# Moving the layer-norm scale-and-shift of both layers from GpSimd to the ScalarEngine, with a third hook block and carried-over hooks

A Trainium2 kernel in raw Bass, reviewed for correctness before it was run.

## The reference

~~~python
import numpy as np
import jax
import jax.numpy as jnp
def _softmax(x, axis=-1):
    return jax.nn.softmax(x, axis=axis)
def _gelu(x):
    return jax.nn.gelu(x, approximate=True)
def _silu(x):
    return jax.nn.silu(x)
def _sigmoid(x):
    return jax.nn.sigmoid(x)
def _layernorm(x, axis=-1, eps=1e-5):
    m = jnp.mean(x, axis=axis, keepdims=True)
    v = jnp.var(x, axis=axis, keepdims=True)
    return (x - m) / jnp.sqrt(v + eps)
def _scatter_add(tgt, idx, src, axis=0):
    return tgt.at[idx].add(src)
def _segment_sum(src, seg, n):
    return jax.ops.segment_sum(src, seg, n)
kernel_name = 'mk_adj_resnorm_d2_adj_128_ea44a4'
def setup_inputs(seed: int = 0):
    np.random.seed(seed)
    _w = jnp.asarray
    def _rec_inputs():
        import jax
        import jax.numpy as jnp
        _gk = jax.random.key(seed)
        x = -0.000929 + 1 * jax.random.normal(jax.random.fold_in(_gk, 1), (8192, 128), jnp.float32)
        _w = (1.0 + jnp.arange(8192, dtype=jnp.float32)) ** -0.5
        _w = _w / _w.mean()
        _pij = jnp.clip(0.000976562 * _w[:, None] * _w[None, :], 0.0, 1.0)
        _a = jax.random.uniform(jax.random.fold_in(_gk, 2), (8192, 8192)) < _pij
        _a = jnp.logical_or(_a, jnp.swapaxes(_a, -1, -2))
        _a = jnp.logical_or(_a, jnp.eye(8192, dtype=bool))
        _af = _a.astype(jnp.float32)
        _af = _af * jax.random.uniform(jax.random.fold_in(_gk, 3), (8192, 8192), jnp.float32, 0.05, 5.41998)
        adj = _af
        return x, adj
    x, adj = _rec_inputs()
    def _L0_gnn_setup():
        import jax, jax.numpy as jnp
        import numpy as np
        IN_F, OUT_F = (128, 128)
        R, LEV, N = (2, 2, 8192)
        JD = (R - 1) * LEV + 1
        key = jax.random.key(seed)
        ks = jax.random.split(key, 7)
        x = jax.random.normal(ks[0], (N, IN_F), dtype=jnp.float32)
        d_list = jax.random.uniform(ks[1], (JD, N), dtype=jnp.float32)
        U = jax.random.normal(ks[2], (N, N), dtype=jnp.float32)
        Vt = jax.random.normal(ks[3], (N, N), dtype=jnp.float32)
        bound = float(np.sqrt(6.0 / (IN_F + OUT_F)))
        weight = jax.random.uniform(ks[4], (IN_F, OUT_F), dtype=jnp.float32, minval=-bound, maxval=bound)
        filt = jax.random.uniform(ks[5], (JD, N), dtype=jnp.float32, minval=0.9, maxval=1.1)
        bias = jnp.zeros((OUT_F,), dtype=jnp.float32)
        return {'x': x, 'd_list': d_list, 'U': U, 'Vt': Vt, 'weight': weight, 'filt': filt, 'bias': bias}
    _L0_gnn_all = _L0_gnn_setup()
    _L0_gnn_in = {k: v for k, v in _L0_gnn_all.items() if k in ('d_list', 'weight', 'filt', 'bias', )}
    del _L0_gnn_all
    def _L1_gnn_setup():
        import jax, jax.numpy as jnp
        import numpy as np
        N, E, D = (8192, 8192, 128)
        key = jax.random.key(seed)
        k1, k2 = jax.random.split(key)
        X = jax.random.normal(k1, (N, D), dtype=jnp.float32)
        H = jax.random.uniform(k2, (N, E), dtype=jnp.float32)
        return {'X': X, 'H': H}
    _L1_gnn_all = _L1_gnn_setup()
    _L1_gnn_in = {k: v for k, v in _L1_gnn_all.items() if k in ()}
    del _L1_gnn_all
    return {
        "x": x,
        "adj": adj,
        "L0_gnn_d_list": _L0_gnn_in["d_list"],
        "L0_gnn_weight": _L0_gnn_in["weight"],
        "L0_gnn_filt": _L0_gnn_in["filt"],
        "L0_gnn_bias": _L0_gnn_in["bias"],
    }
def reference(x, adj, L0_gnn_d_list, L0_gnn_weight, L0_gnn_filt, L0_gnn_bias):
    import jax
    import jax.numpy as jnp
    def _L0_gnn_ref(x, d_list, U, Vt, weight, filt, bias):
        import jax, jax.numpy as jnp
        import numpy as np
        IN_F, OUT_F = (128, 128)
        R, LEV, N = (2, 2, 8192)
        JD = (R - 1) * LEV + 1
        xw = x @ weight
        Vxw = Vt @ xw
        scale = jnp.sum(d_list * filt * d_list, axis=0)
        out = U @ (scale[:, None] * Vxw)
        return out + bias
    def _L1_gnn_ref(X, H):
        import jax, jax.numpy as jnp
        import numpy as np
        N, E, D = (8192, 8192, 128)
        msg = jnp.matmul(H.T, X)
        inv_deg = 1.0 / H.sum(axis=0)
        inv_deg = jnp.where(jnp.isinf(inv_deg), 0.0, inv_deg)
        return msg * inv_deg[:, None]
    x = _layernorm(x + _L0_gnn_ref(x, L0_gnn_d_list, adj, adj, L0_gnn_weight, L0_gnn_filt, L0_gnn_bias), axis=-1)
    x = _layernorm(x + _L1_gnn_ref(x, adj), axis=-1)
    return x
_drawn_inputs = setup_inputs
def setup_inputs(seed=0):
    import zlib
    import numpy as np
    out = dict(_drawn_inputs(seed))
    spreads = {'L0_gnn_bias': (0.0, 0.1)}
    factors = {}
    for name, (base, spread) in spreads.items():
        noise = np.random.default_rng([zlib.crc32(name.encode()), seed]).standard_normal(out[name].shape)
        drawn = base * np.exp(spread * noise) if base else spread * noise
        out[name] = jnp.asarray(drawn.astype(out[name].dtype))
    for name, factor in factors.items():
        out[name] = (out[name] * factor).astype(out[name].dtype)
    return out
~~~

## The kernel before

This version passed the check below.

~~~python
from contextlib import ExitStack
import concourse.bass as bass
from concourse import mybir
F32 = mybir.dt.float32
F32R = mybir.dt.float32r
BF16 = mybir.dt.bfloat16
U32 = mybir.dt.uint32
ALU = mybir.AluOpType
ACT = mybir.ActivationFunctionType
AX = mybir.AxisListType
P = 128
CHUNK = 1024
BANK = 512
HALVES = CHUNK // BANK
TILES = CHUNK // P
PAIR = 1
UNITS = TILES // PAIR
UNIT = PAIR * CHUNK
HALF = UNITS // 2
QUARTER = UNITS // 4
LO_RING = UNITS // 2
EPS = 1e-5
LARGEST_WITHOUT_INVERSE = 2.0 ** -128
def build(nc, x, A, AT, d, filt, weight, bias, out):
    N = x.shape[0]
    NC = N // CHUNK
    T = N // P
    NR = d.shape[1]
    assert NC % 2 == 0 and NC >= 6
    A_units = A.rearrange("(j u two p) i -> j u p two i", u=UNITS, two=PAIR, p=P)
    AT_units = AT.rearrange("(j u two p) i -> j u p two i", u=UNITS, two=PAIR, p=P)
    x_chunks = x.rearrange("(c t p) f -> c p t f", t=TILES, p=P)
    out_chunks = out.rearrange("(c t p) f -> c p t f", t=TILES, p=P)
    def first_block3(I):
        return NC * NC + NC * (NC + 1) // 2 + NC * I
    with ExitStack() as ctx:
        def sb(name, shape, dt=F32):
            return ctx.enter_context(nc.sbuf_tensor(name, shape, dt))
        def sem(name):
            return ctx.enter_context(nc.semaphore(name))
        features = sb("features", [P, 2, N])
        partial = sb("partial", [P, N])
        raw = sb("raw", [P, UNITS, UNIT])
        assert N >= UNITS * UNIT
        slots = [raw[:, :, :], partial[:, 0:UNITS * UNIT].rearrange("p (u n) -> p u n", u=UNITS)]
        hi = sb("hi", [P, UNITS, UNIT], F32R)
        lo = sb("lo", [P, LO_RING, UNIT], F32R)
        HB = TILES // 2 * P
        w_hi = sb("w_hi", [P, 2, 2, HB], F32R)
        w_lo = sb("w_lo", [P, 2, 2, HB], F32R)
        turn = sb("turn", [P, CHUNK])
        rows = sb("rows", [P, TILES, P])
        deg_parts = sb("deg_parts", [P, NC, T])
        inv_deg = sb("inv_deg", [P, T])
        no_inv = sb("no_inv", [P, T], U32)
        zero_col = sb("zero_col", [P, T])
        ones = sb("ones", [P, T])
        abs_deg = sb("abs_deg", [P, T])
        d_sb = sb("d_sb", [P, NR, T])
        filt_sb = sb("filt_sb", [P, NR, T])
        scale = sb("scale", [P, T])
        w_sb = sb("w_sb", [P, P])
        bias_sb = sb("bias_sb", [P, 1])
        ident = sb("ident", [P, P])
        zeros = sb("zeros", [P, BANK], BF16)
        stats = sb("stats", [P, TILES, 6])
        mean2 = sb("mean2", [P, TILES])
        spread = sb("spread", [P, TILES])
        var4 = sb("var4", [P, TILES])
        rstd = sb("rstd", [P, TILES])
        half_rstd = sb("half_rstd", [P, TILES])
        minus_half = sb("minus_half", [P, TILES])
        shift = sb("shift", [P, TILES])
        main = [ctx.enter_context(nc.psum_tensor(f"main{p}", [P, HALVES, BANK], F32)) for p in range(2)]
        side = [ctx.enter_context(nc.psum_tensor(f"side{p}", [P, HALVES, BANK], F32)) for p in range(2)]
        main.append(side[0])
        x_loaded = [sem(f"x_loaded{c}") for c in range(NC)]
        small_loaded = sem("small_loaded")
        w_loaded = sem("w_loaded")
        consts_ready = sem("consts_ready")
        CONSTS = 6
        x_turned = sem("x_turned")
        x_turn_ready = sem("x_turn_ready")
        xw_summed = sem("xw_summed")
        xw_ready = sem("xw_ready")
        side_zeroed = sem("side_zeroed")
        scale_step = sem("scale_step")
        raw_loaded = [[sem(f"raw_loaded{s}_{u}") for u in range(UNITS)] for s in range(2)]
        hi_ready = sem("hi_ready")
        lo_ready = sem("lo_ready")
        unit_done = sem("unit_done")
        w_hi_ready = sem("w_hi_ready")
        w_lo_ready = sem("w_lo_ready")
        turn_ready = sem("turn_ready")
        turned = sem("turned")
        released = sem("released")
        stored = sem("stored")
        rows_free = sem("rows_free")
        residual_added = sem("residual_added")
        stats_ready = sem("stats_ready")
        factor_step = sem("factor_step")
        norm_ready = sem("norm_ready")
        scaled = sem("scaled")
        normed = sem("normed")
        deg_step = sem("deg_step")
        block = ctx.enter_context(nc.Block())
        x_turned_bank = side[1][:, :, :].rearrange("p h n -> p (h n)")
        xw_bank = main[1][:, :, :].rearrange("p h n -> p (h n)")
        XW_AHEAD = 2
        def walk(eng, work, epilogue, xw=None):
            def chunk1(I):
                par, B = I % 2, NC * I
                def single(J, B, hooks={}):
                    work(1, I, J, B, par, False, hooks)
                def dual(J, B):
                    work(1, I, J, B, par, True, {})
                lead = 3 if I == 1 else 1
                for k in range(lead):
                    single(I + k, B + k, epilogue(1, I - 1, I - 1, 1 - par, B)[0] if k == 0 else {})
                pairs = min(NC - I - lead, I)
                with eng.Fori(0, pairs) as k:
                    dual(k, B + lead + 2 * k)
                    single(I + lead + k, B + lead + 1 + 2 * k)
                if I + lead + pairs < NC:
                    with eng.Fori(I + lead + pairs, NC) as J:
                        single(J, B - I + pairs + J)
                if pairs < I:
                    with eng.Fori(pairs, I) as J:
                        dual(J, B + NC - I + J)
            def last_chunk1():
                B = NC * (NC - 1)
                work(1, NC - 1, NC - 1, B, 1, False, epilogue(1, NC - 2, NC - 2, 0, B)[0])
                work(1, NC - 1, 0, B + 1, 1, True, {})
                work(1, NC - 1, 1, B + 2, 1, True, {})
                def three(k):
                    work(1, NC - 1, 2 + k, B + 3 + 3 * k, 1, True, {})
                    work(2, 0, k, B + 4 + 3 * k, 0, False, {})
                    work(2, 1, 1 + k, B + 5 + 3 * k, 2, False, {})
                three(0)
                with eng.Fori(1, NC - 3) as k:
                    three(k)
                return B + 3 * (NC - 2)
            for J in range(NC):
                work(1, 0, J, J, 0, False, xw(J) if xw else {})
            for I in range(1, NC - 1):
                chunk1(I)
            B = last_chunk1()
            kind, chunk, left = 1, NC - 1, 1
            for I in range(NC):
                acc = 2 if I == 1 else I % 2
                hooks = epilogue(kind, chunk, NC + I - 1, left, B)
                first_J = I + (NC - 3 if I < 2 else 0)
                peeled = min(NC - first_J, 2)
                for k in range(peeled):
                    work(2, I, first_J + k, B + k, acc, False, hooks[k])
                if first_J + peeled < NC:
                    with eng.Fori(first_J + peeled, NC) as J:
                        work(2, I, J, B - first_J + J, acc, False, {})
                B += NC - first_J
                kind, chunk, left = 2, I, acc
            def chunk3(I, par, kind):
                B = first_block3(I)
                hooks = epilogue(kind, I - 1 if kind == 3 else NC - 1, 2 * NC + I - 1, 1 - par, B)
                def pair(k, even_hooks, odd_hooks):
                    n, F = NC // 2 * I + k, first_block3(0)
                    even, odd = (0, F + n + 1, 2), (1, n - 1, 2)
                    if isinstance(n, int) and n < 2:
                        even = (0, F + 2 * n, 1)
                        odd = (0, F + 1, 1) if n == 0 else (1, 0, 0)
                    work(3, I, 2 * k, B + 2 * k, par, False, even_hooks, even)
                    work(3, I, 2 * k + 1, B + 2 * k + 1, par, False, odd_hooks, odd)
                pair(0, hooks[0], hooks[1])
                pair(1, hooks[2], {})
                with eng.Fori(2, NC // 2) as k:
                    pair(k, {}, {})
            chunk3(0, 0, 2)
            with eng.Fori(0, NC // 2 - 1) as q:
                chunk3(2 * q + 1, 1, 3)
                chunk3(2 * q + 2, 0, 3)
            chunk3(NC - 1, 1, 3)
            for hooks in epilogue(3, NC - 1, 3 * NC - 1, 1, first_block3(NC)):
                for hook in hooks.values():
                    hook()
        def is_first(B):
            return isinstance(B, int) and B == 0
        def run_hook(hooks, u):
            if (u + 1) % QUARTER == 0 and u // QUARTER in hooks:
                hooks[u // QUARTER]()
        def operands(phase, dual):
            return slice(0, 2) if dual else slice(1, 2) if phase == 2 else slice(0, 1)
        @block.sync
        def _(sp):
            sp.dma_start(w_sb[:, :], weight).then_inc(w_loaded, 16)
            def load_x(c):
                sp.dma_start(partial[:, c * CHUNK:(c + 1) * CHUNK].rearrange("p (t f) -> p t f", f=P),
                             x_chunks[c]).then_inc(x_loaded[c], 16)
            for c in range(XW_AHEAD):
                load_x(c)
            def load(phase, I, J, B, acc, dual, hooks, slot=None):
                which, used, back = slot or (0, B, 1)
                units = A_units if phase == 3 else AT_units
                for u in range(UNITS):
                    if is_first(used) and which == 1:
                        sp.wait_ge(released, NC + ((u + 1) * UNIT - 1) // CHUNK + 2)
                    elif not is_first(B):
                        sp.wait_ge(lo_ready, UNITS * (B - back) + u + 1)
                    sp.dma_start(slots[which][:, u, :].rearrange("p (two i) -> p two i", two=PAIR),
                                 units[J, u, :, :, bass.ds(I * CHUNK, CHUNK)]).then_inc(raw_loaded[which][u], 16)
                    run_hook(hooks, u)
            walk(sp, load, lambda *chunk: ({}, {}, {}),
                 lambda J: {3: lambda: load_x(J + XW_AHEAD)} if J + XW_AHEAD < NC else {})
        @block.gpsimd
        def _(pool):
            pool.memset(ident[:, :], 0.0).then_inc(consts_ready, 1)
            pool.wait_ge(consts_ready, 1)
            pool.affine_select(out=ident[:, :], in_=ident[:, :], compare_op=ALU.not_equal, fill=1.0,
                               base=0, pattern=[[-1, P]], channel_multiplier=1).then_inc(consts_ready, 1)
            pool.memset(zeros[:, :], 0.0).then_inc(consts_ready, 1)
            pool.memset(zero_col[:, :], 0.0).then_inc(consts_ready, 1)
            pool.memset(minus_half[:, :], -0.5).then_inc(consts_ready, 1)
            pool.memset(ones[:, :], 1.0).then_inc(consts_ready, 1)
            pool.wait_ge(consts_ready, CONSTS)
            def norm_factors(chunks):
                even, odd = stats[:, :, 0:3], stats[:, :, 3:6]
                step = 5 * chunks
                pool.wait_ge(stats_ready, 2 * chunks + 2)
                pool.tensor_tensor(var4[:, :], even[:, :, 2], odd[:, :, 2], ALU.add)
                pool.tensor_tensor(mean2[:, :], even[:, :, 1], odd[:, :, 1], ALU.add)
                pool.tensor_tensor(spread[:, :], even[:, :, 1], odd[:, :, 1], ALU.subtract).then_inc(factor_step, 1)
                pool.wait_ge(factor_step, step + 1)
                pool.tensor_tensor(spread[:, :], spread[:, :], spread[:, :], ALU.mult)
                pool.tensor_scalar(var4[:, :], var4[:, :], 4.0 / P, 4.0 * EPS, ALU.mult, ALU.add).then_inc(factor_step, 1)
                pool.wait_ge(factor_step, step + 2)
                pool.tensor_tensor(var4[:, :], var4[:, :], spread[:, :], ALU.add).then_inc(factor_step, 1)
                pool.wait_ge(factor_step, step + 3)
                pool.tensor_tensor(half_rstd[:, :], var4[:, :], minus_half[:, :], ALU.pow).then_inc(factor_step, 1)
                pool.wait_ge(factor_step, step + 4)
                pool.tensor_tensor(mean2[:, :], mean2[:, :], half_rstd[:, :], ALU.mult)
                pool.tensor_tensor(rstd[:, :], half_rstd[:, :], half_rstd[:, :], ALU.add).then_inc(factor_step, 1)
                pool.wait_ge(factor_step, step + 5)
                pool.tensor_tensor(shift[:, :], zero_col[:, 0:TILES], mean2[:, :], ALU.subtract).then_inc(norm_ready, 1)
            def norm(chunks, to):
                norm_factors(chunks)
                per_row = lambda column: column[:, :].unsqueeze(2).to_broadcast([P, TILES, P])
                pool.wait_ge(norm_ready, 2 * chunks + 1)
                pool.tensor_tensor(rows[:, :, :], rows[:, :, :], per_row(rstd), ALU.mult).then_inc(norm_ready, 1)
                pool.wait_ge(norm_ready, 2 * chunks + 2)
                pool.tensor_tensor(to, rows[:, :, :], per_row(shift), ALU.add).then_inc(normed, 1)
            with pool.Fori(0, NC) as c:
                norm(c, features[:, 0, bass.ds(c * CHUNK, CHUNK)].rearrange("p (t f) -> p t f", f=P))
            pool.wait_ge(normed, NC)
            pool.sem_inc(rows_free, 1)
            with pool.Fori(0, NC) as c:
                norm(c + NC, rows[:, :, :])
                pool.wait_ge(normed, c + NC + 1)
                pool.dma_start(out_chunks[c], rows[:, :, :]).then_inc(stored, 16)
                pool.wait_ge(stored, 16 * c + 16)
                pool.sem_inc(rows_free, 1)
        @block.scalar
        def _(act):
            def split_features(phase, I, J, B, dual, half):
                ops = operands(phase, dual)
                if not is_first(B):
                    act.wait_ge(unit_done, UNITS * B - UNITS + HALF * (half + 1))
                if dual:
                    act.wait_ge(scaled, J + 1)
                elif phase == 1:
                    act.wait_ge(xw_ready, J + 1 if is_first(I) else NC)
                elif phase == 2:
                    act.wait_ge(scaled, J + 1)
                else:
                    act.wait_ge(normed, J + 1)
                act.activation(w_hi[:, half, ops, :],
                               features[:, ops, bass.ds(J * CHUNK + half * HB, HB)], ACT.Copy).then_inc(w_hi_ready, 1)
            def split(phase, I, J, B, acc, dual, hooks, slot=None):
                which, used, _ = slot or (0, B, 1)
                for u in range(UNITS):
                    act.wait_ge(raw_loaded[which][u], 16 * used + 16)
                    if not is_first(B):
                        act.wait_ge(unit_done, UNITS * B - UNITS + u + 1)
                    if phase == 1:
                        for k in range(PAIR):
                            part = slice(k * CHUNK, (k + 1) * CHUNK)
                            at = bass.ds(J * TILES + PAIR * u + k, 1)
                            done = act.activation(hi[:, u, part], slots[which][:, u, part], ACT.Copy,
                                                  accum_out=deg_parts[:, I, at])
                        done.then_inc(hi_ready, 1)
                    else:
                        act.activation(hi[:, u, :], slots[which][:, u, :], ACT.Copy).then_inc(hi_ready, 1)
                    if u % HALF == 0:
                        split_features(phase, I, J, B, dual, u // HALF)
                    run_hook(hooks, u)
            def epilogue(kind, chunk, m, acc, done):
                def copy_out():
                    act.wait_ge(unit_done, UNITS * done)
                    summed = main[acc][:, :, :].rearrange("p h n -> p (h n)")
                    if kind == 1:
                        act.activation(rows[:, :, :], side[acc][:, :, :].rearrange("p h (t f) -> p (h t) f", f=P), ACT.Copy)
                    if kind == 2:
                        act.wait_ge(small_loaded, 48)
                        act.activation(turn[:, :], summed, ACT.Identity, bias=bias_sb[:, :]).then_inc(turn_ready, 1)
                    else:
                        act.activation(turn[:, :], summed, ACT.Copy).then_inc(turn_ready, 1)
                return {2: copy_out}, {}, {}
            act.dma_start(d_sb[:, :, :], d).then_inc(small_loaded, 16)
            act.dma_start(filt_sb[:, :, :], filt).then_inc(small_loaded, 16)
            act.dma_start(bias_sb[:, :], bias).then_inc(small_loaded, 16)
            def copy_turned(c):
                act.wait_ge(x_turned, c + 1)
                act.activation(turn[:, :], x_turned_bank, ACT.Copy).then_inc(x_turn_ready, 1)
            def copy_product(c):
                act.wait_ge(xw_summed, c + 1)
                act.activation(features[:, 0, c * CHUNK:(c + 1) * CHUNK], xw_bank, ACT.Copy).then_inc(xw_ready, 1)
                if c == NC - 1:
                    act.wait_ge(xw_ready, NC)
                    act.sem_inc(released, 1)
            def copy_xw(J):
                c = J + XW_AHEAD - 1
                if J == 0:
                    return {0: lambda: copy_turned(1), 3: lambda: copy_product(1)}
                return {1: lambda: copy_turned(c), 3: lambda: copy_product(c)} if c < NC else {}
            copy_turned(0)
            copy_product(0)
            act.wait_ge(side_zeroed, 1)
            walk(act, split, epilogue, copy_xw)
        @block.vector
        def _(dve):
            def split_features(phase, J, B, dual, half):
                ops = operands(phase, dual)
                dve.wait_ge(w_hi_ready, 2 * B + half + 1)
                dve.tensor_tensor(w_lo[:, half, ops, :],
                                  features[:, ops, bass.ds(J * CHUNK + half * HB, HB)],
                                  w_hi[:, half, ops, :].bitcast(F32), ALU.subtract).then_inc(w_lo_ready, 1)
            def split(phase, I, J, B, acc, dual, hooks, slot=None):
                which, used, _ = slot or (0, B, 1)
                for u in range(UNITS):
                    if u % HALF == 0:
                        split_features(phase, J, B, dual, u // HALF)
                    dve.wait_ge(hi_ready, UNITS * B + u + 1)
                    if not (is_first(B) and u < LO_RING):
                        dve.wait_ge(unit_done, UNITS * B + u + 1 - LO_RING)
                    dve.tensor_tensor(lo[:, u % LO_RING, :], slots[which][:, u, :], hi[:, u, :].bitcast(F32),
                                      ALU.subtract).then_inc(lo_ready, 1)
                    run_hook(hooks, u)
            def invert_degrees():
                deg = inv_deg[:, :]
                dve.tensor_reduce(deg, deg_parts[:, :, :].rearrange("p c t -> p t c"), AX.X,
                                  ALU.add).then_inc(deg_step, 1)
                dve.wait_ge(deg_step, 1)
                dve.scalar_tensor_tensor(out=abs_deg[:, :], in0=deg, scalar=-1.0, in1=deg, op0=ALU.mult,
                                         op1=ALU.max).then_inc(deg_step, 1)
                dve.wait_ge(deg_step, 2)
                dve.tensor_scalar(no_inv[:, :], abs_deg[:, :], LARGEST_WITHOUT_INVERSE, None,
                                  ALU.is_le).then_inc(deg_step, 1)
                dve.wait_ge(deg_step, 3)
                dve.copy_predicated(deg, no_inv[:, :], ones[:, :]).then_inc(deg_step, 1)
                dve.wait_ge(deg_step, 4)
                dve.reciprocal(inv_deg[:, :], deg).then_inc(deg_step, 1)
                dve.wait_ge(deg_step, 5)
                dve.copy_predicated(inv_deg[:, :], no_inv[:, :], zero_col[:, :]).then_inc(deg_step, 1)
                dve.wait_ge(deg_step, 6)
            def epilogue(kind, chunk, m, acc, done):
                def turned_rows(banks):
                    return banks[acc][:, :, :].rearrange("p h (t f) -> p (h t) f", f=P)
                tiles = bass.ds(chunk * TILES, TILES)
                columns = bass.ds(chunk * CHUNK, CHUNK)
                def per_row(column):
                    return column[:, tiles].unsqueeze(2).to_broadcast([P, TILES, P])
                def keep_rows():
                    dve.wait_ge(turned, m + 1)
                    dve.tensor_tensor(features[:, 1, columns].rearrange("p (t f) -> p t f", f=P),
                                      turned_rows(main), per_row(scale), ALU.mult).then_inc(scaled, 1)
                    kept = partial[:, columns].rearrange("p (t f) -> p t f", f=P)
                    dve.tensor_tensor(kept, turned_rows(side), kept, ALU.add).then_inc(released, 1)
                def add_up():
                    dve.wait_ge(turned, m + 1)
                    if kind == 2:
                        if chunk:
                            dve.wait_ge(normed, chunk)
                        dve.tensor_tensor(rows[:, :, :], turned_rows(main),
                                          partial[:, columns].rearrange("p (t f) -> p t f", f=P),
                                          ALU.add).then_inc(released, 1)
                    else:
                        dve.wait_ge(rows_free, chunk + 1)
                        dve.tensor_tensor(rows[:, :, :], turned_rows(main), per_row(inv_deg), ALU.mult)\
                           .then_inc(released, 1)
                def add_residual():
                    dve.wait_ge(released, m + 2)
                    dve.tensor_tensor(rows[:, :, :], rows[:, :, :],
                                      features[:, 0, columns].rearrange("p (t f) -> p t f", f=P),
                                      ALU.add).then_inc(residual_added, 1)
                def statistics(tiles):
                    if kind == 2:
                        dve.wait_ge(released, m + 2)
                    else:
                        dve.wait_ge(residual_added, chunk + 1)
                    for t in tiles:
                        done = dve.bn_stats(stats[:, t, :], rows[:, t, :])
                    done.then_inc(stats_ready, 1)
                first_half = lambda: statistics(range(TILES // 2))
                last_half = lambda: statistics(range(TILES // 2, TILES))
                if kind == 1:
                    return {3: keep_rows}, {}, {}
                if kind == 3:
                    return {3: add_up}, {1: add_residual, 3: first_half}, {1: last_half}
                if chunk == NC - 2:
                    return {3: lambda: (add_up(), first_half(), last_half())}, {}, {}
                return {3: add_up}, {0: first_half, 1: last_half}, {3: invert_degrees} if m == 2 * NC - 1 else {}
            dve.memset(side[0][:, :, :], 0.0).then_inc(side_zeroed, 1)
            dve.wait_ge(small_loaded, 48)
            dve.tensor_tensor(filt_sb[:, :, :], d_sb[:, :, :], filt_sb[:, :, :], ALU.mult).then_inc(scale_step, 1)
            dve.wait_ge(scale_step, 1)
            dve.tensor_tensor(filt_sb[:, :, :], filt_sb[:, :, :], d_sb[:, :, :], ALU.mult).then_inc(scale_step, 1)
            dve.wait_ge(scale_step, 2)
            dve.tensor_tensor(scale[:, :], filt_sb[:, 0, :], filt_sb[:, 1, :], ALU.add).then_inc(scale_step, 1)
            for r in range(2, NR):
                dve.wait_ge(scale_step, r + 1)
                dve.tensor_tensor(scale[:, :], scale[:, :], filt_sb[:, r, :], ALU.add).then_inc(scale_step, 1)
            dve.wait_ge(scale_step, NR + 1)
            dve.wait_ge(consts_ready, CONSTS)
            walk(dve, split, epilogue)
        @block.tensor
        def _(pe):
            def multiply(phase, J, B, acc, dual, hooks, first):
                into = (main[acc], side[acc] if dual else None)
                for u in range(UNITS):
                    half, base = u // HALF, (u % HALF) * PAIR * P
                    weights = [[w[:, half, op, base + k * P:base + (k + 1) * P] for k in range(PAIR)]
                               for w in (w_hi, w_lo) for op in range(2)]
                    start = first and u == 0
                    def add(tile, w, start):
                        for n, op in enumerate((0, 1) if dual else (1,) if phase == 2 else (0,)):
                            for k in range(PAIR):
                                for b in range(HALVES):
                                    done = pe.matmul(into[n][:, b, :], weights[2 * w + op][k],
                                                     tile[:, k * CHUNK + b * BANK:k * CHUNK + (b + 1) * BANK],
                                                     start=start and k == 0, stop=False, skip_group_check=True)
                        return done
                    if u % HALF == 0:
                        pe.wait_ge(w_lo_ready, 2 * B + half + 1)
                    pe.wait_ge(hi_ready, UNITS * B + u + 1)
                    add(hi[:, u, :], 0, start)
                    add(hi[:, u, :], 1, False)
                    pe.wait_ge(lo_ready, UNITS * B + u + 1)
                    add(lo[:, u % LO_RING, :], 0, False).then_inc(unit_done, 1)
                    run_hook(hooks, u)
            def work(phase, I, J, B, acc, dual, hooks, slot=None):
                first = isinstance(J, int) and J == (0 if phase == 3 else I)
                if first:
                    n = NC * (phase - 1) + (0 if phase == 2 and I == 1 else I)
                    if not is_first(n):
                        pe.wait_ge(released, n)
                    if phase == 1 and not (isinstance(I, int) and I == 0):
                        for b in range(HALVES):
                            pe.matmul(side[acc][:, b, :], zeros[:, 0:P], zeros[:, :], start=True, stop=False,
                                      skip_group_check=True)
                multiply(phase, J, B, acc, dual, hooks, first)
            def epilogue(kind, chunk, m, acc, done):
                def transpose():
                    pe.wait_ge(turn_ready, m + 1)
                    pairs = ((side, rows[:, :, :].rearrange("p t f -> p (t f)")),) if kind == 1 else ()
                    for banks, source in (*pairs, (main, turn[:, :])):
                        for h in range(HALVES):
                            for t in range(BANK // P):
                                done = pe.transpose(banks[acc][:, h, t * P:(t + 1) * P],
                                                    source[:, h * BANK + t * P:h * BANK + (t + 1) * P], ident[:, :])
                    done.then_inc(turned, 1)
                return {1: transpose}, {}, {}
            def turn_x(c):
                pe.wait_ge(x_loaded[c], 16)
                if c:
                    pe.wait_ge(x_turn_ready, c)
                for t in range(TILES):
                    at = slice(t * P, (t + 1) * P)
                    done = pe.transpose(x_turned_bank[:, at], partial[:, c * CHUNK + t * P:c * CHUNK + (t + 1) * P],
                                        ident[:, :])
                done.then_inc(x_turned, 1)
            def multiply_x(c):
                pe.wait_ge(x_turn_ready, c + 1)
                if c:
                    pe.wait_ge(xw_ready, c)
                for t in range(TILES):
                    at = slice(t * P, (t + 1) * P)
                    done = pe.matmul(xw_bank[:, at], turn[:, at], w_sb[:, :], start=True, stop=True,
                                     skip_group_check=True)
                done.then_inc(xw_summed, 1)
            def multiply_xw(J):
                c = J + XW_AHEAD
                if J == 0:
                    return {0: lambda: multiply_x(1), 2: lambda: turn_x(2), 3: lambda: multiply_x(2)}
                return {1: lambda: turn_x(c), 3: lambda: multiply_x(c)} if c < NC else {}
            pe.wait_ge(consts_ready, CONSTS)
            pe.wait_ge(w_loaded, 16)
            turn_x(0)
            multiply_x(0)
            turn_x(1)
            walk(pe, work, epilogue, multiply_xw)
def kernel(x, adj, L0_gnn_d_list, L0_gnn_weight, L0_gnn_filt, L0_gnn_bias):
    import numpy as np
    import concourse.bacc as bacc
    from concourse.bass_utils import run_bass_kernel_spmd
    def by_row_tile(a):
        a = np.asarray(a)
        return np.ascontiguousarray(a.reshape(a.shape[0], -1, P).transpose(2, 0, 1))
    x, adj, bias = np.asarray(x), np.asarray(adj), np.asarray(L0_gnn_bias)
    arrays = {
        "x": np.ascontiguousarray(x),
        "A": np.ascontiguousarray(adj),
        "AT": np.ascontiguousarray(adj.T),
        "d": by_row_tile(L0_gnn_d_list),
        "filt": by_row_tile(L0_gnn_filt),
        "weight": np.ascontiguousarray(np.asarray(L0_gnn_weight)),
        "bias": np.ascontiguousarray(bias.reshape(P, 1)),
    }
    nc = bacc.Bacc("TRN2", target_bir_lowering=False, num_devices=1)
    args = [nc.dram_tensor(name, a.shape, F32, kind="ExternalInput").ap() for name, a in arrays.items()]
    out = nc.dram_tensor("out", x.shape, F32, kind="ExternalOutput").ap()
    build(nc, *args, out)
    r = run_bass_kernel_spmd(nc, [arrays], core_ids=[0])
    return r.results[0]["out"]
~~~

## The change

GpSimd used to make two full passes over `rows` for each chunk to apply the layer norm. It now computes only the small per-row factors, and the ScalarEngine applies `rstd * row + shift` with one Identity activation per row tile, using per-partition scale and bias. The work is issued as two halves inside the third block after each chunk boundary, so that it interleaves with the splitting of the adjacency tiles. Where a chunk of the second product has fewer than three blocks, the remaining hooks are carried into the first block of the next chunk.

~~~diff
--- before.py
+++ after.py
@@ -145,21 +145,24 @@
             for I in range(1, NC - 1):
                 chunk1(I)
             B = last_chunk1()
             kind, chunk, left = 1, NC - 1, 1
+            late = {}
             for I in range(NC):
                 acc = 2 if I == 1 else I % 2
                 hooks = epilogue(kind, chunk, NC + I - 1, left, B)
                 first_J = I + (NC - 3 if I < 2 else 0)
-                peeled = min(NC - first_J, 2)
+                peeled = min(NC - first_J, 3)
+                left_over = {u: hook for group in hooks[peeled:3] for u, hook in group.items()}
                 for k in range(peeled):
-                    work(2, I, first_J + k, B + k, acc, False, hooks[k])
+                    work(2, I, first_J + k, B + k, acc, False, {**late, **hooks[k]})
+                    late = {}
                 if first_J + peeled < NC:
                     with eng.Fori(first_J + peeled, NC) as J:
                         work(2, I, J, B - first_J + J, acc, False, {})
                 B += NC - first_J
-                kind, chunk, left = 2, I, acc
-            def chunk3(I, par, kind):
+                kind, chunk, left, late = 2, I, acc, left_over
+            def chunk3(I, par, kind, late={}):
                 B = first_block3(I)
                 hooks = epilogue(kind, I - 1 if kind == 3 else NC - 1, 2 * NC + I - 1, 1 - par, B)
                 def pair(k, even_hooks, odd_hooks):
                     n, F = NC // 2 * I + k, first_block3(0)
@@ -168,13 +171,13 @@
                         even = (0, F + 2 * n, 1)
                         odd = (0, F + 1, 1) if n == 0 else (1, 0, 0)
                     work(3, I, 2 * k, B + 2 * k, par, False, even_hooks, even)
                     work(3, I, 2 * k + 1, B + 2 * k + 1, par, False, odd_hooks, odd)
-                pair(0, hooks[0], hooks[1])
+                pair(0, {**late, **hooks[0]}, hooks[1])
                 pair(1, hooks[2], {})
                 with eng.Fori(2, NC // 2) as k:
                     pair(k, {}, {})
-            chunk3(0, 0, 2)
+            chunk3(0, 0, 2, late)
             with eng.Fori(0, NC // 2 - 1) as q:
                 chunk3(2 * q + 1, 1, 3)
                 chunk3(2 * q + 2, 0, 3)
             chunk3(NC - 1, 1, 3)
@@ -238,22 +241,15 @@
                 pool.tensor_tensor(mean2[:, :], mean2[:, :], half_rstd[:, :], ALU.mult)
                 pool.tensor_tensor(rstd[:, :], half_rstd[:, :], half_rstd[:, :], ALU.add).then_inc(factor_step, 1)
                 pool.wait_ge(factor_step, step + 5)
                 pool.tensor_tensor(shift[:, :], zero_col[:, 0:TILES], mean2[:, :], ALU.subtract).then_inc(norm_ready, 1)
-            def norm(chunks, to):
-                norm_factors(chunks)
-                per_row = lambda column: column[:, :].unsqueeze(2).to_broadcast([P, TILES, P])
-                pool.wait_ge(norm_ready, 2 * chunks + 1)
-                pool.tensor_tensor(rows[:, :, :], rows[:, :, :], per_row(rstd), ALU.mult).then_inc(norm_ready, 1)
-                pool.wait_ge(norm_ready, 2 * chunks + 2)
-                pool.tensor_tensor(to, rows[:, :, :], per_row(shift), ALU.add).then_inc(normed, 1)
             with pool.Fori(0, NC) as c:
-                norm(c, features[:, 0, bass.ds(c * CHUNK, CHUNK)].rearrange("p (t f) -> p t f", f=P))
-            pool.wait_ge(normed, NC)
+                norm_factors(c)
+            pool.wait_ge(normed, 2 * NC)
             pool.sem_inc(rows_free, 1)
             with pool.Fori(0, NC) as c:
-                norm(c + NC, rows[:, :, :])
-                pool.wait_ge(normed, c + NC + 1)
+                norm_factors(c + NC)
+                pool.wait_ge(normed, 2 * (c + NC) + 2)
                 pool.dma_start(out_chunks[c], rows[:, :, :]).then_inc(stored, 16)
                 pool.wait_ge(stored, 16 * c + 16)
                 pool.sem_inc(rows_free, 1)
         @block.scalar
@@ -268,9 +264,9 @@
                     act.wait_ge(xw_ready, J + 1 if is_first(I) else NC)
                 elif phase == 2:
                     act.wait_ge(scaled, J + 1)
                 else:
-                    act.wait_ge(normed, J + 1)
+                    act.wait_ge(normed, 2 * J + 2)
                 act.activation(w_hi[:, half, ops, :],
                                features[:, ops, bass.ds(J * CHUNK + half * HB, HB)], ACT.Copy).then_inc(w_hi_ready, 1)
             def split(phase, I, J, B, acc, dual, hooks, slot=None):
                 which, used, _ = slot or (0, B, 1)
@@ -300,9 +296,18 @@
                         act.wait_ge(small_loaded, 48)
                         act.activation(turn[:, :], summed, ACT.Identity, bias=bias_sb[:, :]).then_inc(turn_ready, 1)
                     else:
                         act.activation(turn[:, :], summed, ACT.Copy).then_inc(turn_ready, 1)
-                return {2: copy_out}, {}, {}
+                def norm_rows(tiles):
+                    act.wait_ge(norm_ready, m - NC + 1)
+                    for t in tiles:
+                        to = features[:, 0, bass.ds(chunk * CHUNK + t * P, P)] if kind == 2 else rows[:, t, :]
+                        done = act.activation(to, rows[:, t, :], ACT.Identity, bias=shift[:, t:t + 1],
+                                              scale=rstd[:, t:t + 1])
+                    done.then_inc(normed, 1)
+                norm = {} if kind == 1 else {0: lambda: norm_rows(range(TILES // 2)),
+                                             1: lambda: norm_rows(range(TILES // 2, TILES))}
+                return {2: copy_out}, {}, norm
             act.dma_start(d_sb[:, :, :], d).then_inc(small_loaded, 16)
             act.dma_start(filt_sb[:, :, :], filt).then_inc(small_loaded, 16)
             act.dma_start(bias_sb[:, :], bias).then_inc(small_loaded, 16)
             def copy_turned(c):
@@ -375,9 +380,9 @@
                 def add_up():
                     dve.wait_ge(turned, m + 1)
                     if kind == 2:
                         if chunk:
-                            dve.wait_ge(normed, chunk)
+                            dve.wait_ge(normed, 2 * chunk)
                         dve.tensor_tensor(rows[:, :, :], turned_rows(main),
                                           partial[:, columns].rearrange("p (t f) -> p t f", f=P),
                                           ALU.add).then_inc(released, 1)
                     else:
~~~

## The check

The check is the build for the chip, then a run in the instruction-level simulator with its race detector on. The run must end, and the outputs must be finite and agree with the reference within bounds. The ways it can end:

A. it passes
B. a data race: two accesses to the same memory (SBUF, PSUM or DRAM) that nothing orders, a PSUM bank conflict among them
C. a semaphore race: a wait that different increments can meet, or an increment or clear that is not ordered with a wait and can change what the wait sees
D. deadlock or hang: instructions wait on each other for ever, whether the build finds the cycle, the simulator stops, or the run times out
E. NaN or inf turns up in an output or on the way
F. wrong values: finite, but they differ from the reference by more than the check allows
G. a read of memory that was never written or still holds another tile's data, or an access out of bounds
H. the build refuses the kernel: no space, an operand or instruction that the hardware rules do not allow, or a check of the builder such as low-precision accumulation
I. the chip stops the program with an error

## The review, before the run

**Semaphore counts.** `norm_ready` now rises once per chunk. ScalarE waits for `m - NC + 1`. For kind 2, m = 8 + chunk gives chunk + 1; for kind 3, m = 16 + chunk gives chunk + 9. Both match GpSimd's order. `normed` rises twice per chunk, and its waits (`2 * chunk`, `2 * J + 2`, `2 * NC`, `2 * (c + NC) + 2`) agree with that. Each of these semaphores has one incrementing engine, so no semaphore race appears.

**`rstd`, `shift`, `stats`.** GpSimd overwrites `rstd` and `shift` for chunk c+1 only after `stats_ready` reaches 2c+4. VectorE raises that after `add_up`, which waited for `normed` of chunk c. In phase 3 the order comes from `rows_free` and GpSimd's own wait on `normed`. Safe.

**`rows` and `features`.** ScalarE reads `rows` after `norm_ready`, hence after `bn_stats`. The next `add_up` waits for `normed` or `rows_free`. The write to `features[:, 0]` follows all phase 1 reads, because the statistics come later in VectorE's program. Phase 3 reads wait for `2 * J + 2`. Safe.

**Carried hooks.** I=1 and I=6 have two blocks and I=7 has one. ScalarE's late keys {0, 1} do not collide with `{2: copy_out}`. VectorE and PE carry nothing that matters. Chunk 6 is normalised in block J=0 of `chunk3(0)` and chunk 7 in block J=2, both before their features are read. The third peeled block has J different from I, so PE's `first` is unaffected.

**Build.** Identity with `[P, 1]` scale and bias is an ordinary activation, and the slices are in bounds.

**Hook positions, kind 2.** VectorE takes both halves of the statistics in block 1, after u=1 and u=3 (chunk 6: at the end of block 0). ScalarE's norm comes in block 2 or in the next chunk's first block. ScalarE has then already issued every `hi` unit VectorE needs to reach the statistics, so the wait can be met.

**Hook positions, kind 3.** VectorE's table is unchanged: `{3: add_up}, {1: add_residual, 3: first_half}, {1: last_half}`. `last_half` therefore runs in block 2, quarter 1. With `QUARTER` = 2, `run_hook` fires it after u=3. ScalarE's `norm` is also in block 2, and its key 0 fires after u=1.

With numbers, for `chunk3(1)` (chunk 0 of the second layer):
- B = 64 + 36 + 8 = 108, so block J=2 is block 110.
- ScalarE issues `hi` units 0 and 1, bringing `hi_ready` to 882. It then stops at `act.wait_ge(norm_ready, m - NC + 1)` with m = 16, so it waits for 9. `norm_ready` is 8.
- GpSimd gives the ninth increment after `pool.wait_ge(stats_ready, 2 * chunks + 2)` with chunks = 8, so it waits for 18. Sixteen came from phase 2 and one from `first_half`, which makes 17.
- VectorE would give the eighteenth in `last_half`, after its u=3. At u=2 it stops at `dve.wait_ge(hi_ready, UNITS * B + u + 1)`, which is 883.
- Only ScalarE's unit 2 can raise `hi_ready` to 883, and that unit stands behind its hook.

ScalarE waits for GpSimd, GpSimd for VectorE, and VectorE for ScalarE. No other code increments these semaphores. PE stops on `hi_ready` 883 as well, and SP stops once `lo_ready` no longer rises. The timing of the engines does not matter, because the cycle lies in program order.

Before the change ScalarE had no hook in block 2, so VectorE reached u=3 freely. Moving `last_half` ahead of ScalarE's wait, or norm to a later quarter or block, would break the cycle.

**Numerics.** `rstd * row + shift` is the same fp32 formula in a fused form. Harmless.

**Least trusted place:** ScalarE's `0: lambda: norm_rows(...)` in the same block as VectorE's kind 3 `{1: last_half}`.

A 3%, B 2%, C 1%, D 91%, E 0.5%, F 1%, G 0.5%, H 1%, I 0%.

Forecast: D.

## The result

The version deadlocked.

~~~text
DeadlockException: Deadlock detected!
simulate(): machine quiescent with 24 timeline(s) still parked — deadlock:
  core 0 I-11771: parked on SemWait { wait: SyncWait { sync_type: semaphore, id: 133, ant_name: Some("hi_ready"), wait_mode: sem_ge_reg, wait_value: None, wait_reg: Some("DVE_tmp_11767") }, receive_overhead_ns: 11 }
  core 0 I-19388: parked on DeviceAcquire { device: Engine { engine: PE, component: WAIT_STAGE }, role: OTHER, parts: DeviceParts { mask: 65535, mode: 0 } }
  core 0 I-19388: parked on SemWait { wait: SyncWait { sync_type: semaphore, id: 133, ant_name: Some("hi_ready"), wait_mode: sem_ge_reg, wait_value: None, wait_reg: Some("PE_tmp_19385") }, receive_overhead_ns: 29 }
  core 0 I-19389: parked on DeviceAcquire { device: Engine { engine: PE, component: WAIT_STAGE }, role: OTHER, parts: DeviceParts { mask: 65535, mode: 0 } }
  core 0 I-19390: parked on DeviceAcquire { device: Engine { engine: PE, component: WAIT_STAGE }, role: OTHER, parts: DeviceParts { mask: 65535, mode: 0 } }
  core 0 I-19391: parked on DeviceAcquire { device: Engine { engine: PE, component: WAIT_STAGE }, role: OTHER, parts: DeviceParts { mask: 65535, mode: 0 } }
  core 0 I-19393: parked on DeviceAcquire { device: Engine { engine: PE, component: WAIT_STAGE }, role: OTHER, parts: DeviceParts { mask: 65535, mode: 0 } }
  core 0 I-19394: parked on DeviceAcquire { device: Engine { engine: PE, component: WAIT_STAGE }, role: OTHER, parts: DeviceParts { mask: 65535, mode: 0 } }
  core 0 I-19396: parked on DeviceAcquire { device: Engine { engine: PE, component: WAIT_STAGE }, role: OTHER, parts: DeviceParts { mask: 65535, mode: 0 } }
  core 0 I-21014: parked on SemWait { wait: SyncWait { sync_type: semaphore, id: 134, ant_name: Some("lo_ready"), wait_mode: sem_ge_reg, wait_value: None, wait_reg: Some("SP_tmp_2684") }, receive_overhead_ns: 0 }
  core 0 I-21104: parked on DeviceAcquire { device: Engine { engine: Pool, component: WAIT_STAGE }, role: OTHER, parts: DeviceParts { mask: 65535, mode: 0 } }
  core 0 I-3517: parked on SemWait { wait: SyncWait { sync_type: semaphore, id: 144, ant_name: Some("stats_ready"), wait_mode: sem_ge_reg, wait_value: None, wait_reg: Some("Pool_tmp_3514") }, receive_overhead_ns: 35 }
  core 0 I-3518: parked on DeviceAcquire { device: Engine { engine: Pool, component: WAIT_STAGE }, role: OTHER, parts: DeviceParts { mask: 65535, mode: 0 } }
  core 0 I-3519: parked on DeviceAcquire { device: Engine { engine: Pool, component: WAIT_STAGE }, role: OTHER, parts: DeviceParts { mask: 65535, mode: 0 } }
[cut]
~~~

## The repair

A later version passed the same check. Against the failing version:

~~~diff
--- before.py
+++ after.py
@@ -173,7 +173,7 @@
                     work(3, I, 2 * k, B + 2 * k, par, False, even_hooks, even)
                     work(3, I, 2 * k + 1, B + 2 * k + 1, par, False, odd_hooks, odd)
                 pair(0, {**late, **hooks[0]}, hooks[1])
-                pair(1, hooks[2], {})
+                pair(1, hooks[2], hooks[3])
                 with eng.Fori(2, NC // 2) as k:
                     pair(k, {}, {})
             chunk3(0, 0, 2, late)
@@ -210,7 +210,7 @@
                     sp.dma_start(slots[which][:, u, :].rearrange("p (two i) -> p two i", two=PAIR),
                                  units[J, u, :, :, bass.ds(I * CHUNK, CHUNK)]).then_inc(raw_loaded[which][u], 16)
                     run_hook(hooks, u)
-            walk(sp, load, lambda *chunk: ({}, {}, {}),
+            walk(sp, load, lambda *chunk: ({}, {}, {}, {}),
                  lambda J: {3: lambda: load_x(J + XW_AHEAD)} if J + XW_AHEAD < NC else {})
         @block.gpsimd
         def _(pool):
@@ -306,7 +306,7 @@
                     done.then_inc(normed, 1)
                 norm = {} if kind == 1 else {0: lambda: norm_rows(range(TILES // 2)),
                                              1: lambda: norm_rows(range(TILES // 2, TILES))}
-                return {2: copy_out}, {}, norm
+                return ({2: copy_out}, {}, {}, norm) if kind == 3 else ({2: copy_out}, {}, norm, {})
             act.dma_start(d_sb[:, :, :], d).then_inc(small_loaded, 16)
             act.dma_start(filt_sb[:, :, :], filt).then_inc(small_loaded, 16)
             act.dma_start(bias_sb[:, :], bias).then_inc(small_loaded, 16)
@@ -405,12 +405,12 @@
                 first_half = lambda: statistics(range(TILES // 2))
                 last_half = lambda: statistics(range(TILES // 2, TILES))
                 if kind == 1:
-                    return {3: keep_rows}, {}, {}
+                    return {3: keep_rows}, {}, {}, {}
                 if kind == 3:
-                    return {3: add_up}, {1: add_residual, 3: first_half}, {1: last_half}
+                    return {3: add_up}, {1: add_residual, 3: first_half}, {1: last_half}, {}
                 if chunk == NC - 2:
-                    return {3: lambda: (add_up(), first_half(), last_half())}, {}, {}
-                return {3: add_up}, {0: first_half, 1: last_half}, {3: invert_degrees} if m == 2 * NC - 1 else {}
+                    return {3: lambda: (add_up(), first_half(), last_half())}, {}, {}, {}
+                return {3: add_up}, {0: first_half, 1: last_half}, {3: invert_degrees} if m == 2 * NC - 1 else {}, {}
             dve.memset(side[0][:, :, :], 0.0).then_inc(side_zeroed, 1)
             dve.wait_ge(small_loaded, 48)
             dve.tensor_tensor(filt_sb[:, :, :], d_sb[:, :, :], filt_sb[:, :, :], ALU.mult).then_inc(scale_step, 1)
@@ -470,7 +470,7 @@
                                 done = pe.transpose(banks[acc][:, h, t * P:(t + 1) * P],
                                                     source[:, h * BANK + t * P:h * BANK + (t + 1) * P], ident[:, :])
                     done.then_inc(turned, 1)
-                return {1: transpose}, {}, {}
+                return {1: transpose}, {}, {}, {}
             def turn_x(c):
                 pe.wait_ge(x_loaded[c], 16)
                 if c:
~~~

## Which parts matter

Each of these was run through the same check:

- only the part of the repair at lines 176 to 176 (from `pair(1, hooks[2], {})`) of the failing version: was refused by the build ("IndexError: tuple index out of range /   line 194, in build: @block.sync /   line 213, in _: walk(sp, load, lambda *chunk: ({}, {}, {}),")
- the repair without its part at lines 213 to 213 (from `walk(sp, load, lambda *chunk: ({}, {}, {}),`) of the failing version: was refused by the build ("IndexError: tuple index out of range /   line 194, in build: @block.sync /   line 213, in _: walk(sp, load, lambda *chunk: ({}, {}, {}),")
- the repair without its part at lines 309 to 309 (from `return {2: copy_out}, {}, norm`) of the failing version: was refused by the build ("IndexError: tuple index out of range /   line 255, in build: @block.scalar /   line 330, in _: walk(act, split, epilogue, copy_xw)")
- the repair without its part at lines 408 to 413 (from `return {3: keep_rows}, {}, {}`) of the failing version: was refused by the build ("IndexError: tuple index out of range /   line 331, in build: @block.vector /   line 426, in _: walk(dve, split, epilogue)")
- the repair without its part at lines 473 to 473 (from `return {1: transpose}, {}, {}`) of the failing version: was refused by the build ("IndexError: tuple index out of range /   line 427, in build: @block.tensor /   line 502, in _: walk(pe, work, epilogue, multiply_xw)")
- only the part of the repair at lines 213 to 213 (from `walk(sp, load, lambda *chunk: ({}, {}, {}),`) of the failing version: deadlocked, as before

## Why

**The fault.** The change gives ScalarE a hook in the third block after a chunk boundary, `norm = {} if kind == 1 else {0: lambda: norm_rows(range(TILES // 2)),`. It leaves VectorE's kind 3 table as it was: `{3: add_up}, {1: add_residual, 3: first_half}, {1: last_half}`. Both third entries run in the same block, through `pair(1, hooks[2], {})`. `QUARTER` is 2, so `run_hook` fires key 0 after u=1 and key 1 after u=3.

**Code order on the engines.** The first such place is `chunk3(1)`, trip q=0. There B = 64 + 36 + 8 = 108, so block J=2 is block 110.

- ScalarE issues `hi` units 0 and 1, which brings `hi_ready` to 882. Its key 0 hook then waits at `act.wait_ge(norm_ready, m - NC + 1)`. With m = 16 that is 9, and phase 2 left `norm_ready` at 8. Unit 2 comes after this wait in ScalarE's program.
- GpSimd gives the ninth increment at the end of `norm_factors(8)`. That begins with `pool.wait_ge(stats_ready, 2 * chunks + 2)`, a wait for 18. The count is 16 from phase 2 plus 1 from `first_half`.
- VectorE gives the eighteenth in `last_half`, after its u=3. Before that, at u=2, it waits at `dve.wait_ge(hi_ready, UNITS * B + u + 1)` for 883.

So ScalarE waits for GpSimd, GpSimd for VectorE and VectorE for ScalarE. All three positions are fixed by program order, so no timing avoids it.

**The message.** VectorE and PE are parked on `hi_ready` and GpSimd on `stats_ready`. SP is parked on `lo_ready`: its loads with `back` 2 need 883 for block 112 unit 2, and `lo_ready` stopped at 882. The `DeviceAcquire` lines on `WAIT_STAGE` fit PE and Pool instructions queued behind a parked one; one of them carries the id of PE's parked instruction, I-19388, itself. The waits are `sem_ge_reg`, which for VectorE, PE and SP fits a place inside `eng.Fori(0, NC // 2 - 1)`, where `chunk3(1)` lies; GpSimd's wait is in its own `pool.Fori(0, NC)`.

Kind 2 escapes because both statistics halves run a block earlier than ScalarE's norm. For chunk 6, `add_up` and both halves run together after u=7 of the block before.

**The repair.** Two lines move the work. ScalarE returns `({2: copy_out}, {}, {}, norm) if kind == 3`, and `chunk3` passes the fourth entry with `pair(1, hooks[2], hooks[3])`. Norm for kind 3 now runs in block J=3. ScalarE has issued all eight `hi` units of block 2 by then, so VectorE can reach u=3 and `last_half`. The cycle is removed, not hidden. Kind 2 keeps norm in its third entry.

The other parts only give the epilogues of SP, VectorE and PE a fourth, empty entry. They change no ordering, but the build needs them: with any one missing, it stops with `IndexError: tuple index out of range`. The SP part alone deadlocked as before, so that part is no cure.

**Not settled.** No shown run leaves out only the `pair` line, and none has the two working lines without the padding get past the build. That these two carry the cure is read from the code. The printed dump shows no ScalarE wait on `norm_ready` (it is cut), and it gives no register values, so block 110 and 883 are counted from the code. Keeping three entries and moving the kind 3 norm to keys 2 and 3 of the same block should also break the cycle (not run).

## On a chip

The same hang should be expected on a chip, because the waits form a cycle in program order that no timing can satisfy. This rests on the code and on the Trainium skill's "Debugging Trainium Hangs", which lists an unsatisfiable set of semaphore waits as a cause of a hung kernel; it was not run on a chip.

## The review in hindsight

The review was right, in letter and in cause. The deciding step was to turn hook keys into unit numbers for both engines in one block: "With `QUARTER` = 2, `run_hook` fires it after u=3", against "its key 0 fires after u=1". It then put numbers on all three waits (883, 9 and 18) and found each one short by exactly the increment that stood behind another engine's wait.

It also treated kind 2 and kind 3 separately. The kind 2 path really is safe, and stopping there would have suggested a pass. One of its proposed cures, moving norm "to a later quarter or block", is what the repair does by block. The dump agrees with it on VectorE, PE, SP and GpSimd; the ScalarE wait it predicted does not appear in the printed part. No real flaw shows in the argument.

## What to carry to other kernels

When work moves onto an engine that also feeds a pipeline, every new wait in that engine's stream holds back everything it would issue afterwards. Find the increment that meets the new wait, follow it back across the engines, and check that none of the steps needs something issued after the wait. Do this in unit numbers within the block, once for each kind of chunk, because a placement that is safe for one hook table (kind 2 here) can form a cycle with another (kind 3).
